# A change to a kernel

A Trainium2 kernel in raw Bass. Each change is traced through the code before it is run; then its result is given, and at the end why.

## The inputs

From the reference program:

~~~python
kernel_name = 'mk_sandwich_d2_jaxref_r8_255d4e'
~~~

The reference program's inputs, by name, type and shape:

~~~text
L0_attn_hidden_states: float32 [2, 1024, 256]
L0_attn_slope_rate: float32 [16, 1, 1]
L0_attn_w_qkv: float32 [6144, 256]
L0_attn_w_gate: float32 [2048, 256]
L0_attn_w_out: float32 [256, 2048]
L0_attn_norm_w: float32 [2048]
L0_ffn_gate_w: float32 [16, 256]
L0_ffn_w_gate_up: float32 [16, 256, 352]
L0_ffn_w_down: float32 [16, 176, 256]
L0_ffn_shared_gate_up: float32 [256, 704]
L0_ffn_shared_down: float32 [352, 256]
L1_attn_Wq: float32 [256, 256]
L1_attn_bq: float32 [256]
L1_attn_Wk: float32 [256, 32]
L1_attn_bk: float32 [32]
L1_attn_Wv: float32 [256, 32]
L1_attn_bv: float32 [32]
L1_attn_Wo: float32 [256, 256]
L1_attn_bo: float32 [256]
L1_ffn_w_gate_up: float32 [2048, 256]
L1_ffn_w_down: float32 [256, 1024]
~~~

## The kernel

This version passes the check below. Parts that the changes do not touch are left out, as marked.

~~~python
import numpy as np
import concourse.bass as bass
from concourse import mybir
from concourse.alu_op_type import AluOpType as ALU
from contextlib import ExitStack
F32 = mybir.dt.float32
F32R = mybir.dt.float32r
BF16 = mybir.dt.bfloat16
I32 = mybir.dt.int32
ACT = mybir.ActivationFunctionType
AX = mybir.AxisListType
P = 128
BATCH, SEQ, HID = 2, 1024, 256
TOK = BATCH * SEQ
TT = TOK // P
# ... lines 16 to 23 left out
DMA = 16
# ... lines 25 to 31 left out
class Scope:
# ... lines 33 to 37 left out
    def __exit__(self, *a):
        numbers = sorted(s.num for s in self.sems)
        while numbers:
# ... lines 41 to 43 left out
            self.nc.gpsimd.sem_clear(range(numbers[0], numbers[0] + n))
            numbers = numbers[n:]
        return self.stack.__exit__(*a)
    def sb(self, name, shape, dt=F32):
        return self.stack.enter_context(self.nc.sbuf_tensor(f"{self.name}_{name}", shape, dt))
    def banks(self, n, first=0):
        return [self.stack.enter_context(self.nc.psum_tensor(f"{self.name}_bank{i}", [P, SEG], F32)) for i in range(n)]
    def sem(self, name):
        self.sems.append(self.stack.enter_context(self.nc.semaphore(f"{self.name}_{name}")))
        return self.sems[-1]
class Chain:
    def __init__(self, eng, sem, base=0):
        self.eng, self.sem, self.base, self.n = eng, sem, base, 0
    def step(self, ins):
        self.n += 1
        ins.then_inc(self.sem, 1)
    def link(self, ins):
        self.step(ins)
        self.wait()
    def wait(self):
        self.eng.wait_ge(self.sem, self.base + self.n)
class Decays:
    def __init__(self, c, keep):
        self.keep = keep
# ... lines 68 to 70 left out
        self.key, self.chunk = c.sb("key_decay", [P, NH]), c.sb("chunk_decay", [P, NH])
        self.slopes_in, self.numbered, self.ready, self.exps, self.masked = (c.sem(n) for n in ("slopes_in", "numbered", "ready", "exps", "masked"))
    def load(self, sp, slope):
        sp.dma_start(self.slopes[:], slope.rearrange("h a b -> (a b) h").broadcast_to([P, NH])).then_inc(self.slopes_in, DMA)
    def pool_start(self, pool):
        ident = self.keep.ident
        numbers = dict(allow_small_or_imprecise_dtypes=True)
        pool.memset(ident[:], 0.0).then_inc(self.numbered, 1)
        pool.iota(self.ages[:], pattern=[[1, P]], base=0, channel_multiplier=-1, **numbers).then_inc(self.numbered, 1)
        pool.iota(self.rows[:], pattern=[[1, P]], base=1, channel_multiplier=0, **numbers).then_inc(self.numbered, 1)
        pool.iota(self.cols[:], pattern=[[0, 1]], base=P - 1, channel_multiplier=-1, **numbers).then_inc(self.numbered, 1)
# ... lines 82 to 84 left out
    def dve_start(self, dve):
# ... lines 86 to 88 left out
        dve.tensor_scalar(self.neg[:], self.slopes[:], -1.0, None, ALU.mult).then_inc(self.ready, 1)
# ... lines 90 to 104 left out
class Norms:
    ROUNDS = SEGS + 2
    def __init__(self, c, keep, tag, y, banks, z_all=None, pool_from=SEGS + 1):
        self.pool_from, self.added, self.z_y_ready = pool_from, c.sem(f"{tag}_added"), c.sem(f"{tag}_z_y")
        self.keep, self.y, self.banks, self.z_all = keep, y, banks, z_all
        sb = lambda n, shape, dt=F32: c.sb(f"{tag}_{n}", shape, dt)
# ... lines 111 to 119 left out
    def tiles(self, a, g):
        return a[:, g * TPS:(g + 1) * TPS, :]
    def span(self, r):
        return slice(0 if r < SEGS and self.y is not None else TPS, 2 * TPS if r >= 1 else TPS)
    def dve_round(self, dve, chain, r, y_wait=None, split=True):
        n = r - self.first
        if r <= SEGS:
            if self.y is not None and 1 <= r < self.pool_from:
                xs = self.tiles(self.keep.x, r - 1)
# ... lines 129 to 145 left out
            dve.tensor_scalar(self.spread[:, at], self.mean_var[:, at, 1], LN_EPS, None, ALU.add).then_inc(self.spread_ready, 1)
        if r >= 2 and split:
            self.dve_low(dve, r - 2)
        if r <= SEGS:
            dve.wait_ge(self.root_ready, n + 1)
            chain.link(dve.reciprocal(self.scale[:, at], self.root[:, at]))
            dve.scalar_tensor_tensor(self.shift[:, at], self.mean_var[:, at, 0], -1.0, self.scale[:, at], ALU.mult, ALU.mult).then_inc(self.affine_ready, 1)
# ... lines 153 to 161 left out
    def dve_low(self, dve, g):
        for k in range(KT):
            dve.wait_ge(self.high, KT * g + k + 1)
            at = slice(g * SEG, (g + 1) * SEG)
            dve.tensor_tensor(self.keep.xT_lo[:, k, at], self.banks[k][:], self.keep.xT_hi[:, k, at].bitcast(F32),
                              ALU.subtract).then_inc(self.low, 1)
    def pool_add(self, pool, r):
        pool.wait_ge(self.z_y_ready, (r - self.pool_from + 1) * TPS)
        xs = self.tiles(self.keep.x, r - 1)
        pool.tensor_tensor(xs, xs, self.z_y[:], ALU.add).then_inc(self.added, 1)
# ... lines 172 to 198 left out
class AttentionOutput:
    def __init__(self, c, keep, y):
        self.keep, self.y = keep, y
# ... lines 202 to 213 left out
    def dve_factor(self, dve, g, banks):
        at = self.columns(g)
        dve.wait_ge(self.sums, g + 1)
        dve.tensor_scalar(self.spread[:, at], banks[0][:, 0:2 * TPS].rearrange("p (t a) -> p t a", a=2)[:, :, 0],
                          1.0 / (NH * HD), RMS_EPS, ALU.mult, ALU.add).then_inc(self.spread_ready, 1)
# ... lines 219 to 240 left out
def linear_attention(nc, keep, x, slope, w_pairs, wout_pairs, norm_w, output, after):
    with Scope(nc, "lin") as c:
# ... lines 243 to 247 left out
        two = lambda n, dt=F32: c.sb(n, [P, 2, SEG], dt)
# ... lines 249 to 255 left out
        sem = c.sem
# ... lines 257 to 434 left out
        def accumulate(dve, t, seg):
            for f in range(KT):
                dve.wait_ge(w_mm, 2 * t + 1 + f)
                part = keep.acc[:, seg, f, :]
                dve.tensor_tensor(part, part, bank[4 + f][:], ALU.add).then_inc(acc_sb, 1)
        def dve_pass(dve, hp, first, last, chain, norms_chain=None):
            for seg in range(SEGS):
# ... lines 442 to 445 left out
                if seg == 0:
# ... lines 447 to 452 left out
                    dve.tensor_scalar(half_norm[:], norm_in[:, two], 0.5, None, ALU.mult).then_inc(heads_sb, 1)
                    dve.wait_ge(heads_sb, hp + 1)
                for a in range(2):
                    dve.wait_ge(q_sb, 2 * t + 1 + a)
                    dve.tensor_tensor(C4(qd[:, a, :]), C4(q[:, a, :]), q_dec[:, a:a + 1, :].broadcast_to([P, TPS, P]),
                                      ALU.mult).then_inc(qd_sb, 1)
                for a in range(2):
                    dve.wait_ge(s_mm, 2 * t + 1 + a)
                    dve.tensor_tensor(C4(st[:, a, :]), C4(bank[2 + a][:]), mask[:, a:a + 1, :].broadcast_to([P, TPS, P]),
                                      ALU.mult).then_inc(st_sb, 1)
# ... lines 463 to 471 left out
                for a in range(2):
                    dve.wait_ge(d_mm, 2 * t + 1 + a)
                    for j in range(n_states(seg)):
# ... lines 475 to 478 left out
                        else:
                            dve.wait_ge(state_sb, states(t, seg, a, j) if j else states(t - 1, seg - 1, a, n_states(seg - 1)))
                            dve.scalar_tensor_tensor(new, state[:, a, j, :], c_dec[:, a:a + 1], grown, ALU.mult, ALU.add).then_inc(state_sb, 1)
# ... lines 482 to 493 left out
        def pool_pass(pool, hp, first):
            for seg in range(SEGS):
                part = keep.squares[:, seg * SEG:(seg + 1) * SEG]
                for a in range(2):
# ... lines 498 to 501 left out
                    pool.tensor_tensor(part, part, sq[:, a, :], ALU.add).then_inc(squares_sb, 1)
# ... lines 503 to 505 left out
        with nc.Block() as block:
            @block.sync
            def _(sp):
                decays.load(sp, slope)
                tiles = x.rearrange("b (t p) f -> p (b t) f", p=P)
                for g in range(SEGS):
                    at = slice(g * TPS, (g + 1) * TPS)
                    sp.dma_start(keep.x[:, at, :], tiles[:, at, :]).then_inc(x_in[g], DMA)
# ... lines 514 to 517 left out
                with sp.Fori(0, PAIRS - 1) as hp:
                    sp.wait_ge(w_lo_done, 2 * hp + 2)
                    sp.dma_start(raw[:], w_pairs[bass.ds(hp + 1, 1)].rearrange("a p k n -> (a p) k n")).then_inc(raw_in, DMA)
                    sp.wait_ge(wo_done, 2 * hp + 2)
                    sp.dma_start(raw_out[:], wout_pairs[bass.ds(hp + 1, 1)].rearrange("a p k n -> (a p) k n")).then_inc(raw_out_in, DMA)
# ... lines 523 to 575 left out
    keep.x = c.sb("x", [P, TT, HID])
    keep.xT_hi = c.sb("xT_hi", [P, KT, TOK], F32R)
    keep.xT_lo = c.sb("xT_lo", [P, KT, TOK], F32R)
    keep.ident = c.sb("ident", [P, P])
# ... lines 580 to 587 left out
class Affine:
    def __init__(self, c, tag, used):
        sb = lambda n, shape, dt=F32: c.sb(f"{tag}_{n}", shape, dt)
# ... lines 591 to 603 left out
    def dve_quick_scale(self, dve, chain, g):
        dve.wait_ge(self.stats_ready, TPS * (g + 1))
        dve.tensor_scalar(self.var[:], self.mean_var[:, :, 1], LN_EPS, None, ALU.add).then_inc(self.spread_ready, 1)
        dve.wait_ge(self.root_ready, 1)
        chain.link(dve.reciprocal(self.scale[:], self.t[:]))
        dve.scalar_tensor_tensor(self.shift[:], self.mean_var[:, :, 0], -1.0, self.scale[:], ALU.mult, ALU.mult).then_inc(self.ready, 1)
# ... lines 610 to 612 left out
    def scale_and_shift(self, eng, chain, g):
# ... lines 614 to 620 left out
        eng.tensor_tensor(self.shift[:], self.t[:], self.scale[:], ALU.mult).then_inc(self.ready, 1)
class AddNorm:
    def __init__(self, c, keep, tag, y, z=None, added=None):
# ... lines 624 to 629 left out
    def dve_apply(self, dve, chain, g):
        if g:
            dve.wait_ge(self.added, g)
        for j in range(TPS):
            last = dve.tensor_scalar(self.z[:, j, :], self.y[:, g * TPS + j, :], self.affine.mean_var[:, j, 0:1], self.affine.scale[:, j:j + 1],
                                     ALU.subtract, ALU.mult)
            chain.step(last) if j + 1 < TPS else last.then_inc(self.z_ready, 1)
# ... lines 637 to 642 left out
    def add(self, eng, g):
        eng.wait_ge(self.z_ready, g + 1)
        xs = self.x[:, g * TPS:(g + 1) * TPS, :]
        eng.tensor_tensor(xs, xs, self.z, ALU.add).then_inc(self.added, 1)
# ... lines 647 to 650 left out
class TurnNorm:
    def __init__(self, c, keep, tag, z):
        self.keep, self.banks, self.z = keep, None, z
# ... lines 654 to 674 left out
    def dve_low(self, dve, g):
        for k in range(KT):
            dve.wait_ge(self.high, KT * g + k + 1)
            at = slice(g * SEG, (g + 1) * SEG)
            dve.tensor_tensor(self.keep.xT_lo[:, k, at], self.banks[k][:], self.keep.xT_hi[:, k, at].bitcast(F32),
                              ALU.subtract).then_inc(self.low, 1)
# ... lines 681 to 704 left out
class Swiglu:
    def __init__(self, nc, c, keep, y, banks, widths, start=0, weights=None, place=None):
        self.start = start
        place = place or c
        self.nc, self.keep, self.y, self.bank, self.widths = nc, keep, y, banks, widths
# ... lines 710 to 712 left out
        self.weights = w = weights or SwigluWeights(c, widths)
# ... lines 714 to 729 left out
    def dve_low(self, dve, j):
        w = self.widths[j]
        for i, cols in enumerate(self.columns(j)):
            dve.wait_ge(self.up_hi, 2 * j + i + 1)
            dve.tensor_tensor(self.w_lo[:, :, cols], self.raw[:, :, cols], self.w_hi[:, :, cols].bitcast(F32), ALU.subtract).then_inc(self.up_lo, 1)
        dve.wait_ge(self.down_hi, j + 1)
        dve.tensor_tensor(self.d_lo[0:w, j, :], self.raw_d[0:w, j, :], self.d_hi[0:w, j, :].bitcast(F32), ALU.subtract).then_inc(self.down_lo, 1)
# ... lines 737 to 767 left out
        for cols, to, sem in zip(self.columns(j), (self.bank[b], self.bank[2 + b]), (self.g_mm, self.u_mm)):
# ... lines 769 to 787 left out
def feed_forward(nc, keep, y, before, turn, fetched, out):
    with Scope(nc, "ffn") as c:
# ... lines 790 to 792 left out
        after = AddNorm(c, keep, "after", y, keep.spare, keep.last_added)
        own, pool_own, stored = c.sem("own"), c.sem("pool_own"), keep.stored
        J = net.J
        with nc.Block() as block:
            @block.sync
            def _(sp):
                for g in range(SEGS):
                    sp.wait_ge(after.added, g + 1)
                    at = slice(g * TPS, (g + 1) * TPS)
                    sp.dma_start(out[:, at, :], keep.x[:, at, :]).then_inc(stored, DMA)
                sp.wait_ge(stored, SEGS * DMA)
# ... lines 804 to 883 left out
NE, TOP, INNER = 16, 2, 176
IH = INNER // 2
SLOT_TILES = (TOP * TOK + NE * (P - 1)) // P
SLOT_TILES += SLOT_TILES % 2
SLOTS = SLOT_TILES * P
class Router:
    def __init__(self, nc, c, keep, banks, place):
        self.nc, self.keep = nc, keep
# ... lines 892 to 897 left out
        self.logits_bank, self.turned_bank, self.ranks_bank, self.tokens_bank = banks
# ... lines 899 to 901 left out
        full = lambda n, dt=F32: c.sb(n, [P, TT, NE], dt)
        self.score = keep.squares[:, 0:TT * NE].rearrange("p (t e) -> p t e", e=NE)
        self.key, self.rest, self.one1, self.one2 = (placed(TT, NE) for _ in range(4))
        self.top, self.total, self.best, self.where = (c.sb(n, [P, TT]) for n in ("top", "total", "best", "where"))
        self.chosen = full("chosen", BF16)
        self.before, self.every = c.sb("before", [P, P], BF16), c.sb("every", [P, P], BF16)
        self.rank_first, self.thresholds = c.sb("rank_first", [P, NE]), c.sb("thresholds", [P, NE])
        self.upto, self.counts_over = c.sb("upto", [P, NE, NE]), c.sb("counts_over", [P, NE, NE])
        self.tiles, self.tiles_to, self.base = (c.sb(n, [P, NE]) for n in ("tiles", "tiles_to", "base"))
        self.tile_no, self.expert_f = c.sb("tile_no", [1, SLOT_TILES]), c.sb("expert_f", [1, SLOT_TILES])
        self.row_i, self.tile_i, self.row_f, self.tile_f = (
            [c.sb(f"{n}{b}", [P, TT], dt) for b in range(2)] for n, dt in (("row_i", I32), ("tile_i", I32), ("row_f", F32), ("tile_f", F32)))
        hot = keep.squares[:].bitcast(BF16).rearrange("p (b t r) -> p b t r", b=2, t=TT)
        self.row_hot = [hot[:, b] for b in range(2)]
# ... lines 916 to 924 stand in the diff
            c.sem(n) for n in ("zeroed", "gate_in", "gate_hi", "gate_lo", "made", "logits_mm", "logits_sb", "logits_T_mm"))
        self.score_in, self.shifted, self.exps, self.chosen_ready, self.ranks = (
            c.sem(n) for n in ("score_in", "shifted", "exps", "chosen_ready", "ranks"))
        self.over_e = lambda a: a.rearrange("p (t o) -> p t o", o=1).broadcast_to([P, TT, NE])
        self.over_t = lambda a: a.rearrange("p (o e) -> p o e", o=1).broadcast_to([P, TT, NE])
# ... lines 930 to 932 left out
    def pool_constants(self, pool):
        made, upto, before = self.made, self.upto, self.before
        iota = lambda out, pattern, base, mult: pool.iota(out, pattern=pattern, base=base, channel_multiplier=mult,
                                                          allow_small_or_imprecise_dtypes=True).then_inc(made, 1)
        iota(self.rank_first[:], [[-1, NE]], NE, 0)
        iota(self.thresholds[:], [[P, NE]], 0, 0)
# ... lines 939 to 950 stand in the diff
                           pattern=[[1, P]], channel_multiplier=-1).then_inc(made, 1)
    def dve_row_one_hot(self, dve, b):
        dve.wait_ge(self.rows_ready, 4)
        row = self.row_f[b][:].rearrange("p (t o) -> p t o", o=1).broadcast_to([P, TT, P])
        number = self.row_no[:].rearrange("p (o r) -> p o r", o=1).broadcast_to([P, TT, P])
        dve.tensor_tensor(self.row_hot[b], row, number, ALU.is_equal).then_inc(self.row_hot_ready, 1)
    def dve_token_one_hot(self, dve, chain, b):
# ... lines 958 to 964 stand in the diff
        pe.wait_ge(self.row_hot_ready, 2)
        pe.wait_ge(self.token_hot_ready, 2)
        for b in range(2):
            for t in range(TT):
                last = pe.matmul(self.tokens_bank[:, 0:2 * SLOT_TILES], self.row_hot[b][:, t, :], self.token_hot[b][:, t, :, :].rearrange("p a s -> p (a s)"),
                                 start=b == 0 and t == 0, stop=b == 1 and t == TT - 1)
# ... lines 971 to 979 stand in the diff
    def dve_gate(self, dve):
        dve.wait_ge(self.gate_hi, 1)
        dve.tensor_tensor(self.g_lo[:], self.gate[:], self.g_hi[:].bitcast(F32), ALU.subtract).then_inc(self.gate_lo, 1)
# ... lines 983 to 1008 left out
    def dve_shift(self, dve, chain):
        score, top = self.score, self.top
        dve.wait_ge(self.score_in, SEGS)
        chain.link(dve.tensor_reduce(top[:], score[:], AX.X, ALU.max))
# ... lines 1013 to 1016 left out
    def dve_scores(self, dve, chain):
        score, top, total = self.score, self.top, self.total
        dve.wait_ge(self.exps, 1)
        chain.link(dve.tensor_reduce(total[:], score[:], AX.X, ALU.add))
        chain.link(dve.reciprocal(top[:], total[:]))
        chain.link(dve.tensor_tensor(score[:], score[:], self.over_e(top[:]), ALU.mult))
    def dve_choose(self, dve, chain, n):
        key, best = self.key, self.best
# ... lines 1025 to 1031 stand in the diff
        if n == 0:
            chain.link(dve.scalar_tensor_tensor(self.rest[:], one[:], -2.0, self.score[:], ALU.mult, ALU.add))
        else:
            dve.tensor_tensor(self.chosen[:], self.one1[:], self.one2[:], ALU.add).then_inc(self.chosen_ready, 1)
# ... lines 1036 to 1042 stand in the diff
        for t in range(TT - 1):
            later = TT - 1 - t
            last = pe.matmul(bank[:, (t + 1) * NE:TT * NE].rearrange("p (t e) -> p t e", e=NE), every[:],
                             chosen[:, t:t + 1, :].broadcast_to([P, later, NE]), start=False, stop=t == TT - 2, skip_group_check=True)
        last.then_inc(self.ranks, 1)
    def dve_slots(self, dve, chain):
        counts_over, tiles, tiles_to, base, rest, key, where = (
            self.counts_over, self.tiles, self.tiles_to, self.base, self.rest, self.key, self.where)
        dve.wait_ge(self.ranks, 1)
        per = lambda a: a.rearrange("p (e o) -> p e o", o=1).broadcast_to([P, NE, NE])
        along = lambda a: a.rearrange("p (o e) -> p o e", o=1).broadcast_to([P, NE, NE])
        chain.link(dve.tensor_copy(base[:], self.ranks_bank[:, TT * NE:TT * NE + NE]))
        chain.link(dve.tensor_tensor(counts_over[:], per(base[:]), along(self.thresholds[:]), ALU.is_gt))
        chain.link(dve.tensor_reduce(tiles[:], counts_over[:], AX.X, ALU.add))
        chain.link(dve.tensor_tensor(counts_over[:], self.upto[:], along(tiles[:]), ALU.mult))
        chain.link(dve.tensor_reduce(tiles_to[:], counts_over[:], AX.X, ALU.add))
# ... lines 1059 to 1061 left out
        for b, (one, slot) in enumerate(((self.one1, self.keep.slot1), (self.one2, self.keep.slot2))):
# ... lines 1063 to 1069 left out
    def dve_tiles(self, dve, chain):
        ends = self.tiles_to[0:1, :].rearrange("p (o e) -> p o e", o=1).broadcast_to([1, SLOT_TILES, NE])
        numbers = self.tile_no[:].rearrange("p (i o) -> p i o", o=1).broadcast_to([1, SLOT_TILES, NE])
# ... lines 1073 to 1079 left out
def close_attention_and_route(nc, keep, y, output, norms, w_up, w_down, gate_w, tokens_x, expert_up):
    with Scope(nc, "route") as c:
        bank = c.banks(8)
        normed = norms.z_all
        keep.spare = norms.z_y[:]
# ... lines 1085 to 1087 left out
        stored, own = c.sem("stored"), c.sem("own")
# ... lines 1089 to 1091 left out
        with nc.Block() as block:
            @block.sync
            def _(sp):
# ... lines 1095 to 1098 left out
                tiles = tokens_x.rearrange("(t p) f -> p t f", p=P)
                for g in range(SEGS):
                    sp.wait_ge(norms.z_x_ready, g + 1)
                    at = slice(g * TPS, (g + 1) * TPS)
                    sp.dma_start(tiles[:, at, :], normed[:, at, :]).then_inc(stored, DMA)
                sp.wait_ge(stored, SEGS * DMA)
# ... lines 1105 to 1189 left out
def experts(nc, keep, w_down, tokens_x, sorted_y):
    with Scope(nc, "experts") as c:
# ... lines 1192 to 1194 left out
        def tiles(count, width):
            start = used[0]
            used[0] += count * width
            return [place[:, start + b * width:start + (b + 1) * width] for b in range(count)]
        X = 4
        xs, xT, silu, h, hT, ys = tiles(X, HID), tiles(2, KT * P), tiles(2, INNER), tiles(2, INNER), tiles(2, 2 * P), tiles(X, HID)
        xT = [a.rearrange("p (k t) -> p k t", k=KT) for a in xT]
# ... lines 1202 to 1228 stand in the diff
                    return pe.value_load(keep.expert_of[0:1, i:i + 1], min_val=0, max_val=NE - 1)
                def turn_x(i):
                    b = i % 2
                    pe.wait_ge(xs_in[i % X], (i // X + 1) * DMA)
                    if i >= 2:
                        pe.wait_ge(xT_sb, i - 1)
                    for f in range(KT):
                        done = pe.transpose(bank[b][:, f * P:(f + 1) * P], xs[i % X][:, f * P:(f + 1) * P], keep.ident[:])
                    done.then_inc(x_turned, 1)
                def up_product(i, e):
# ... lines 1239 to 1242 left out
                    for f in range(KT):
                        done = pe.matmul(bank[2 + b][:, 0:2 * INNER], xT[b][:, f, :], up[:, bass.ds(e, 1), f, :].rearrange("p a f -> p (a f)"),
# ... lines 1245 to 1254 left out
                def down_product(i, e):
                    b = i % 2
                    pe.wait_ge(hT_sb, i + 1)
                    if i >= 2:
                        pe.wait_ge(ys_sb, i - 1)
# ... lines 1260 to 1281 left out
            def _(act):
                def copy_x(i):
                    act.wait_ge(x_turned, i + 1)
# ... lines 1285 to 1295 left out
            def _(dve):
                for i in range(N + 2):
                    if 1 <= i <= N:
# ... lines 1299 to 1303 left out
                    if i < N:
                        dve.wait_ge(silu_sb, i + 1)
                        if i >= 2:
                            dve.wait_ge(h_turned, i - 1)
                        dve.tensor_tensor(h[i % 2][:], silu[i % 2][:], bank[2 + i % 2][:, INNER:2 * INNER], ALU.mult).then_inc(h_sb, 1)
                    if i >= 2:
# ... lines 1310 to 1322 stand in the diff
    keep.stored, keep.last_added = c.sem("stored"), c.sem("last_added")
def lay_out_moe(gate_w, w_gate_up, w_down):
    return {"gw": np.ascontiguousarray(gate_w.reshape(NE, KT, P).transpose(2, 1, 0)),
            "wgu": np.ascontiguousarray(w_gate_up.reshape(NE, KT, P, 2 * INNER).transpose(0, 2, 1, 3)),
            "wdn": np.ascontiguousarray(w_down.reshape(NE, 2, IH, HID).transpose(0, 2, 1, 3))}
WH, WD, WG, WIN = 16, 16, 2, 32
REP = WH // WG
STEP = WIN // 2
USED = SEQ // WIN * STEP + STEP
WPAIRS = SEQ // WIN // 2
GD = WG * WD
RR = REP // 4
class WindowWeights:
    def __init__(self, c):
        sb = c.sb
# ... lines 1338 to 1341 left out
        self.zero, self.arrived, self.split_hi, self.split_lo = (c.sem(n) for n in ("wkv_zero", "win_arrived", "win_split_hi", "win_split_lo"))
    def sp_load(self, sp, w):
# ... lines 1344 to 1350 left out
        for to, source in loads:
            sp.dma_start(to, source).then_inc(self.arrived, DMA)
    def pool_zero(self, pool):
        pool.memset(self.wkv[:], 0.0).then_inc(self.zero, 1)
    def act_high(self, act):
        act.wait_ge(self.arrived, self.loads * DMA)
        act.activation(self.wkv_hi[:], self.wkv[:], ACT.Copy).then_inc(self.split_hi, 1)
        act.activation(self.wq_hi[:], self.wq[:], ACT.Copy).then_inc(self.split_hi, 1)
    def dve_low(self, dve):
        for n, (whole, hi, lo) in enumerate(((self.wkv, self.wkv_hi, self.wkv_lo), (self.wq, self.wq_hi, self.wq_lo))):
            dve.wait_ge(self.split_hi, n + 1)
            dve.tensor_tensor(lo[:], whole[:], hi[:].bitcast(F32), ALU.subtract).then_inc(self.split_lo, 1)
# ... lines 1363 to 1365 left out
class GroupNorm:
    def __init__(self, c, tag, keep, y, tiles, z, turned, power, by_tile=False, by_dve=()):
        self.keep, self.y, self.tiles, self.n, self.power = keep, y, tiles, len(tiles), power
        self.by_tile, self.by_dve = by_tile, by_dve
        sb = lambda n, shape: c.sb(f"{tag}_{n}", shape)
# ... lines 1371 to 1383 left out
    def dve_known(self, dve, chain, k):
# ... lines 1385 to 1388 left out
        dve.tensor_scalar(self.spread[k][:], self.mean_var[k][:, :, 1], LN_EPS, None, ALU.add).then_inc(self.known[k], 1)
    def pool_scale(self, pool, chain, k):
        pool.wait_ge(self.known[k], self.n)
        chain.step(pool.tensor_scalar(self.minus[k][:], self.mean_var[k][:, :, 0], -1.0, None, ALU.mult))
        pool.wait_ge(self.known[k], self.n + 1)
        pool.tensor_tensor(self.scale[k][:], self.spread[k][:], self.power[:, 0:self.n], ALU.pow).then_inc(self.affine_ready[k], 1)
        pool.wait_ge(self.affine_ready[k], 1)
        chain.wait()
        pool.tensor_tensor(self.shift[k][:], self.minus[k][:], self.scale[k][:], ALU.mult).then_inc(self.affine_ready[k], 1)
    def dve_apply(self, dve, k, tiles, done):
        dve.wait_ge(self.affine_ready[k], 1)
        for i in tiles:
            dve.tensor_scalar(self.part(k, i), self.source(k)[:, self.tiles[i], :], self.mean_var[k][:, i, 0:1], self.scale[k][:, i:i + 1],
                              ALU.subtract, ALU.mult).then_inc(done, 1)
# ... lines 1403 to 1407 left out
    def add(self, eng):
        eng.wait_ge(self.z_ready["y"], self.n)
        for first in range(0, self.n, TPS):
            count = min(TPS, self.n - first)
            xs = self.keep.x[:, self.tiles[first]:self.tiles[first] + count, :]
            eng.tensor_tensor(xs, xs, self.z["y"][first // TPS][:, 0:count, :], ALU.add).then_inc(self.added, 1)
# ... lines 1414 to 1421 left out
    def dve_x_by_tile(self, dve, chain):
        for i in range(self.n + 1):
            if i < self.n:
                dve.wait_ge(self.z_ready["y"], i + 1)
                xs = self.keep.x[:, self.tiles[i], :]
                dve.tensor_tensor(xs, xs, self.part("y", i), ALU.add).then_inc(self.added, 1)
# ... lines 1428 to 1462 left out
    def dve_low(self, dve, banks):
        at, _ = self.columns()
        for k in range(KT):
            dve.wait_ge(self.high, k + 1)
            dve.tensor_tensor(self.keep.xT_lo[:, k, at], banks[k][:], self.keep.xT_hi[:, k, at].bitcast(F32), ALU.subtract).then_inc(self.low, 1)
# ... lines 1468 to 1471 left out
def combine_and_norm(nc, keep, sorted_y, y, window, w):
    keep.sorted_y = sorted_y
def window_attention(nc, keep, y, weights, before, turn, fetched, w):
    with Scope(nc, "tail") as c:
        sb = c.sb
        sorted_y, spare = keep.sorted_y, keep.spare
        q3 = sb("q3", [P, RR, WPAIRS, 4, WIN])
# ... lines 1479 to 1481 left out
            net = Swiglu(nc, c, keep, y, bank, SHARED, SHARED_EARLY, keep.shared, c_h)
            net.split_before = True
        oP = sb("oP", [P, BATCH, RR, WPAIRS * 2 * WIN])
# ... lines 1485 to 1491 stand in the diff
        used = [GroupNorm(c, f"used{b}", keep, y, list(range(b * PER_BATCH, b * PER_BATCH + USED_TILES)), z, True, power, b == 0, (2, 3) if b == 0 else ()) for b in range(BATCH)]
        rest = [GroupNorm(c, f"rest{b}", keep, y, list(range(b * PER_BATCH + USED_TILES, (b + 1) * PER_BATCH)), z, False, power) for b in range(BATCH)]
# ... lines 1494 to 1499 stand in the diff
        kvT = keep.squares[0:2 * GD, 0:BATCH * USED].rearrange("p (b t) -> p b t", b=BATCH)
        q2 = sb("q2", [P, REP, WPAIRS * WIN])
        k2 = sb("k2", [P, 2, WG, WPAIRS * WIN])
        VS = 2 * GD + 2 * WG
        v2 = sb("v2", [P, BATCH, WPAIRS, VS])
        vdup = oP[:, 1].rearrange("p r n -> p (r n)").rearrange("p (m h g k) -> p m h g k", m=WPAIRS, h=2, g=WG)
        less, prob = ([a[:, x, :] for x in range(2)] for a in (net.silu, net.h))
        pT, raw_o = [sb(f"pT{x}", [P, SEG])[:] for x in range(2)], [sb(f"raw_o{x}", [P, 4, VS])[:] for x in range(2)]
        most, inv = ([sb(f"{n}{x}", [P, SEG // WIN]) for x in range(2)] for n in ("most", "inv"))
        o = [sb(f"o{x}", [P, 4 * 2 * GD])[:] for x in range(2)]
        k_zero, v_zero, v_one, vdup_sb, oP_sb = (c.sem(n) for n in ("k_zero", "v_zero", "v_one", "vdup", "oP"))
# ... lines 1511 to 1524 left out
        def arranged(n, part):
            b, rr = n // RR, n % RR
            return (q3[rows(b, 0, 2), rr, PARTS[part]].rearrange("p m r q -> p r m q"),
                    q2[rows(b, 0, 2), rr * 4:rr * 4 + 4, :].rearrange("p r (m q) -> p r m q", q=WIN)[:, :, PARTS[part], :])
        def move_q(eng, b, rr, rs):
            eng.wait_ge(q_sb, 2 * (b * RR + rr) + 2)
            for r in rs:
                for half in range(2):
                    eng.dma_start(q2[rows(b, half), rr * 4 + r, :],
                                  qT[r * GD:(r + 1) * GD, b, rr, half * STEP:half * STEP + WPAIRS * WIN]).then_inc(q_moved[b * RR + rr], DMA)
        def value_blocks(b):
            for half in range(2):
                for g in range(WG):
                    at = (half * WG + g) * WIN
                    col = half * GD + g * WD
                    yield (v2[at:at + WIN, b, :, col:col + WD],
                           v_bank[b][at:at + WIN, :].rearrange("p (m n) -> p m n", n=GD)[:, :, g * WD:(g + 1) * WD])
# ... lines 1542 to 1550 stand in the diff
                            at = b * 2 * GD + half * GD + g * WD
                            sp.dma_start(k2[at:at + WD, half, g, :], kvT[g * WD:(g + 1) * WD, b, half * STEP:half * STEP + WPAIRS * WIN]).then_inc(k_moved[b], DMA)
                    for rr in range(RR):
                        move_q(sp, b, rr, (0, 1) if b == rr == 0 else range(4))
                sp.wait_ge(taken, TT)
# ... lines 1556 to 1561 left out
            @block.gpsimd
            def _(pool):
                chain = Chain(pool, pool_own)
                weights.pool_zero(pool)
# ... lines 1566 to 1589 stand in the diff
                    pool.wait_ge(inv_sb, n + 1)
                    if n >= 2:
                        pool.wait_ge(oP_sb, n - 1)
                    pool.tensor_tensor(o[n % 2].rearrange("p (j i d) -> p j i d", j=4, d=WD), raw_o[n % 2][:, :, 0:2 * GD].rearrange("p j (i d) -> p j i d", d=WD),
                                       inv[n % 2][:].rearrange("p (j i o) -> p j i o", j=4, o=1).broadcast_to([P, 4, 2 * WG, WD]), ALU.mult).then_inc(o_sb, 1)
                    if n == 1:
                        c1.pool_scale(pool, chain, "y")
                    if n == 2:
                        c0.add(pool)
                    if n == 6:
                        c1.add(pool)
# ... lines 1601 to 1605 left out
            def _(dve):
                chain = Chain(dve, own)
                (a, b), (c0, c1) = used, rest
                def weigh(group, *places):
                    for i in places:
                        t = group.tiles[i]
# ... lines 1612 to 1618 stand in the diff
                        group.dve_stats(dve, chain, "y", i)
                def arrange(n, part):
# ... lines 1621 to 1639 stand in the diff
                a.dve_apply(dve, "x", a.by_dve, a.z_dve)
                net.dve_step(dve, chain, *STEPS[5])
                weigh(b, 0, 1)
                a.dve_low(dve, turned)
                a.dve_low_tail(dve, tail_bank[0])
                weigh(b, 2, 3, 4)
# ... lines 1646 to 1649 left out
                for i in range(NJ + 7):
                    if i < NJ:
# ... lines 1652 to 1654 left out
                        dve.tensor_reduce(most[x][:], scores, AX.X, ALU.max).then_inc(most_sb, 1)
# ... lines 1656 to 1676 left out
                    if 4 <= i < NJ + 4:
# ... lines 1678 to 1681 left out
                        dve.reciprocal(inv[n % 2][:].rearrange("p (j i) -> p j i", j=4), raw_o[n % 2][:, :, 2 * GD:VS]).then_inc(inv_sb, 1)
                    if 5 <= i < NJ + 5:
# ... lines 1684 to 1688 left out
                        dve.transpose(oP[:, bb, rr, mq * 4 * 2 * WIN:(mq + 1) * 4 * 2 * WIN], o[n % 2]).then_inc(oP_sb, 1)
# ... lines 1690 to 1692 left out
                    if 7 <= i and JOBS[i - 7][1] == RR - 1:
# ... lines 1694 to 1697 left out
                        dve.tensor_tensor(y[:, 2 * t:2 * t + 2, :], bank[5][:].rearrange("p (a f) -> p a f", a=2),
                                          bo[:].rearrange("p (o f) -> p o f", o=1).broadcast_to([P, 2, HID]), ALU.add).then_inc(y_sb, 1)
# ... lines 1700 to 1705 left out
            def _(act):
                (a, b), (c0, c1) = used, rest
                def take_kv(b):
                    for n in range(2):
                        act.wait_ge(kv_mm, 2 * b + n + 1)
                        act.activation(kvT[:, b, n * HALF:(n + 1) * HALF], kv_bank[b][n][0:2 * GD, 0:HALF], ACT.Identity, bias=bkv[:, 0:1]).then_inc(kv_sb, 1)
# ... lines 1712 to 1725 left out
                def values(b):
                    act.wait_ge(v_one, 2 * WG)
# ... lines 1728 to 1756 left out
                for i in range(NJ + 4):
# ... lines 1758 to 1771 left out
                    if i < NJ:
# ... lines 1773 to 1775 left out
                        act.activation(prob[i % 2], less[i % 2], ACT.Exp, scale=float(WD) ** -0.5).then_inc(prob_sb, 1)
# ... lines 1777 to 1806 left out
            def _(pe):
# ... lines 1808 to 1813 left out
                def project_kv(b):
                    pe.wait_ge(used[b].low, KT + 1)
                    pe.wait_ge(weights.split_lo, 2)
# ... lines 1817 to 1916 left out
    keep = Keep()
# ... lines 1918 to 1936 left out
                before, turn = AddNorm(c_window, keep, "before", y), TurnNorm(c_window, keep, "turn", c_window.sb("turn_z", [P, TPS, HID])[:])
# ... lines 1938 to 1940 left out
def kernel(L0_attn_hidden_states, L0_attn_slope_rate, L0_attn_w_qkv, L0_attn_w_gate, L0_attn_w_out, L0_attn_norm_w,
# ... lines 1942 to 1958 left out
    tokens_x = nc.dram_tensor("tokens_x", (TOK, HID), F32).ap()
    sorted_y = nc.dram_tensor("sorted_y", (SLOTS, HID), F32).ap()
    build_program(nc, a, out, tokens_x, sorted_y)
    return run_bass_kernel_spmd(nc, [arrays], core_ids=[0]).results[0]["out"]
~~~

## The check

Each version is built for the chip and then run in the instruction-level simulator with its race detector on. The run must end, and the outputs must be finite and agree with the reference within bounds. A version can fail by a data race, a semaphore race, a deadlock, NaN or inf, wrong values, a read of memory that it has not written, or a refusal by the build. The simulator fills memory that was never written with NaN and refuses most reads of bytes that still belong to an earlier tile. The race detector takes semaphore waits and drains, with what follows from them, as order. Queue order serves between TensorE's matmuls and transposes, except in the row-tile case below; on another engine it does not order a compute instruction's write after an earlier compute instruction's read, whatever the distance. It also counts as data races, when nothing orders them, two engines on one PSUM bank and 32-partition quadrant, reads included; two matmuls from different row tiles of one tiling mode into one bank and quadrant; and two Pool instructions in which different Q7 cores both read or both write the same 16 partitions, the cores being counted from each operand's start partition. A wait on an engine's compute instruction covers its earlier compute instructions. Most reads of SBUF or PSUM bytes last written under another tensor's name are refused, padding included.

## Change 1, to the kernel above

~~~diff
--- before.py
+++ after.py
@@ -916,9 +916,10 @@
         self.tile_hot = placed(TT, SLOT_TILES)
         self.passed = self.tile_hot.rearrange("p a b -> p (a b)").rearrange("p (s e) -> p s e", e=NE)[0:1]
         self.token_hot = [c.sb(f"token_hot{b}", [P, TT, 2, SLOT_TILES], BF16) for b in range(2)]
-        self.row_no, self.slot_tile_no, self.token_tile_no, self.part_no = (
-            c.sb(n, shape) for n, shape in (("row_no", [P, P]), ("slot_tile_no", [P, SLOT_TILES]), ("token_tile_no", [P, TT]), ("part_no", [P, 1])))
-        self.token_f = c.sb("token_f", [P, SLOT_TILES])
+        self.row_no, self.slot_tile_no, self.part_no = (
+            c.sb(n, shape) for n, shape in (("row_no", [P, P]), ("slot_tile_no", [P, SLOT_TILES]), ("part_no", [P, 1])))
+        self.place_tile_no = [c.sb(f"place_tile_no{b}", [P, TT]) for b in range(TOP)]
+        self.token_f = self.key.rearrange("p t e -> p (t e)")[:, 0:SLOT_TILES]
         self.rows_ready, self.row_hot_ready, self.token_hot_ready, self.tokens_mm = (
             c.sem(n) for n in ("rows", "row_hot", "token_hot", "tokens_mm"))
         self.zeroed, self.gate_in, self.gate_hi, self.gate_lo, self.made, self.logits_mm, self.logits_sb, self.logits_T_mm = (
@@ -939,12 +940,13 @@
         iota(self.tile_no[:], [[1, SLOT_TILES]], 0, 0)
         iota(self.row_no[:], [[1, P]], 0, 0)
         iota(self.slot_tile_no[:], [[1, SLOT_TILES]], 0, 0)
-        iota(self.token_tile_no[:], [[1, TT]], 0, 0)
+        for b in range(TOP):
+            iota(self.place_tile_no[b][:], [[1, TT]], (b - TOP) * TT, 0)
         iota(self.part_no[:], [[0, 1]], 0, 1)
         pool.memset(upto[:], 1.0).then_inc(made, 1)
         pool.memset(before[:], 1.0).then_inc(made, 1)
         pool.memset(self.every[:], 1.0).then_inc(made, 1)
-        pool.wait_ge(made, 10)
+        pool.wait_ge(made, 11)
         pool.affine_select(out=upto[:], in_=upto[:], compare_op=ALU.is_ge, fill=0.0, base=0,
                            pattern=[[1, NE], [-1, NE]], channel_multiplier=0).then_inc(made, 1)
         pool.affine_select(out=before[:], in_=before[:], compare_op=ALU.is_gt, fill=0.0, base=0,
@@ -958,7 +960,7 @@
         tiles = lambda a: a.rearrange("p (t o) -> p t o", o=1).broadcast_to([P, TT, SLOT_TILES])
         number = self.slot_tile_no[:].rearrange("p (o s) -> p o s", o=1).broadcast_to([P, TT, SLOT_TILES])
         chain.link(dve.tensor_tensor(self.tile_hot[:], tiles(self.tile_f[b][:]), number, ALU.is_equal))
-        chain.step(dve.tensor_tensor(self.token_hot[b][:, :, 0, :], self.tile_hot[:], tiles(self.token_tile_no[:]), ALU.mult))
+        chain.step(dve.tensor_tensor(self.token_hot[b][:, :, 0, :], self.tile_hot[:], tiles(self.place_tile_no[b][:]), ALU.mult))
         chain.wait()
         dve.tensor_scalar(self.token_hot[b][:, :, 1, :], self.tile_hot[:], self.part_no[:, 0:1], None, ALU.mult).then_inc(self.token_hot_ready, 1)
     def pe_tokens(self, pe):
@@ -971,9 +973,11 @@
         last.then_inc(self.tokens_mm, 1)
     def dve_tokens(self, dve, chain):
         dve.wait_ge(self.tokens_mm, 1)
-        chain.link(dve.tensor_scalar(self.token_f[:], self.tokens_bank[:, 0:SLOT_TILES], float(P), None, ALU.mult))
-        chain.link(dve.tensor_tensor(self.token_f[:], self.token_f[:], self.tokens_bank[:, SLOT_TILES:2 * SLOT_TILES], ALU.add))
-        chain.link(dve.tensor_copy(self.keep.slot_token[:], self.token_f[:]))
+        chain.link(dve.tensor_scalar(self.token_f, self.tokens_bank[:, 0:SLOT_TILES], float(P), None, ALU.mult))
+        chain.link(dve.tensor_tensor(self.token_f, self.token_f, self.tokens_bank[:, SLOT_TILES:2 * SLOT_TILES], ALU.add))
+        chain.link(dve.tensor_scalar(self.token_f, self.token_f, float(TOP * TOK), None, ALU.add))
+        chain.link(dve.tensor_copy(self.keep.slot_place[:], self.token_f))
+        chain.link(dve.tensor_scalar(self.keep.slot_token[:], self.keep.slot_place[:], TOK - 1, None, ALU.bitwise_and))
     def act_gate(self, act):
         act.wait_ge(self.gate_in, DMA)
         act.activation(self.g_hi[:], self.gate[:], ACT.Copy).then_inc(self.gate_hi, 1)
@@ -1025,7 +1029,7 @@
         left, one, weight = ((self.score, self.one1, self.keep.weight1), (self.rest, self.one2, self.keep.weight2))[n]
         chain.link(dve.tensor_reduce(weight[:], left[:], AX.X, ALU.max))
         chain.link(dve.tensor_tensor(key[:], left[:], self.over_e(weight[:]), ALU.is_equal))
-        dve.wait_ge(self.made, 12)
+        dve.wait_ge(self.made, 13)
         chain.link(dve.tensor_tensor(key[:], key[:], self.over_t(self.rank_first[:]), ALU.mult))
         chain.link(dve.tensor_reduce(best[:], key[:], AX.X, ALU.max))
         chain.link(dve.tensor_tensor(one[:], key[:], self.over_e(best[:]), ALU.is_equal))
@@ -1036,7 +1040,7 @@
     def pe_ranks(self, pe):
         chosen, every, bank = self.chosen, self.every, self.ranks_bank
         pe.wait_ge(self.chosen_ready, 1)
-        pe.wait_ge(self.made, 12)
+        pe.wait_ge(self.made, 13)
         for t in range(TT):
             pe.matmul(bank[:, TT * NE:TT * NE + NE], every[:], chosen[:, t, :], start=t == 0, stop=t == TT - 1, skip_group_check=True)
         pe.matmul(bank[:, 0:TT * NE], self.before[:], chosen[:].rearrange("p t e -> p (t e)"), start=False, stop=False, skip_group_check=True)
@@ -1202,27 +1206,31 @@
         hT = [a[0:IH, :].rearrange("p (i t) -> p i t", i=2) for a in hT]
         bank = c.banks(8)
         down_in = c.sem("down_in")
-        xs_in, stored = keep.xs_in, [c.sem(f"stored{b}") for b in range(X)]
+        xs_in, stored = keep.xs_in, keep.scattered
         x_turned, xT_sb, gu_mm, silu_sb, h_sb, h_turned, hT_sb, y_mm, ys_sb = (
             c.sem(n) for n in ("x_turned", "xT", "gu_mm", "silu", "h", "h_turned", "hT", "y_mm", "ys"))
-        N = SLOT_TILES
+        N, BEHIND = SLOT_TILES, 6
         with nc.Block() as block:
             @block.sync
             def _(sp):
                 for e in range(NE):
                     sp.dma_start(down_w[:, e], w_down[e]).then_inc(down_in, DMA)
-                for i in range(N):
-                    sp.wait_ge(ys_sb, i + 1)
-                    sp.dma_start(sorted_y[i * P:(i + 1) * P, :], ys[i % X][:]).then_inc(stored[i % X], DMA)
-                for b in range(X):
-                    sp.wait_ge(stored[b], len(range(b, N, X)) * DMA)
+                sp.wait_ge(stored, N * DMA)
             @block.gpsimd
             def _(pool):
-                for i in range(N):
-                    if i >= X:
-                        pool.wait_ge(x_turned, i - X + 1)
-                    pool.indirect_dma_start(out=xs[i % X][:], out_offset=None, in_=tokens_x,
-                                            in_offset=bass.IndirectOffsetOnAxis(ap=keep.slot_token[:, i:i + 1], axis=0)).then_inc(xs_in[i % X], DMA)
+                for i in range(N + BEHIND):
+                    if i < N:
+                        if i >= X:
+                            pool.wait_ge(x_turned, i - X + 1)
+                        pool.indirect_dma_start(out=xs[i % X][:], out_offset=None, in_=tokens_x,
+                                                in_offset=bass.IndirectOffsetOnAxis(ap=keep.slot_token[:, i:i + 1], axis=0)).then_inc(xs_in[i % X], DMA)
+                    if i >= BEHIND:
+                        n = i - BEHIND
+                        pool.wait_ge(ys_sb, n + 1)
+                        if n:
+                            pool.wait_ge(stored, n * DMA)
+                        pool.indirect_dma_start(out=sorted_y, out_offset=bass.IndirectOffsetOnAxis(ap=keep.slot_place[:, n:n + 1], axis=0),
+                                                in_=ys[n % X][:], in_offset=None).then_inc(stored, DMA)
             @block.tensor
             def _(pe):
                 def expert(i):
@@ -1310,13 +1318,14 @@
                         n = i - 2
                         dve.wait_ge(y_mm, n + 1)
                         if n >= X:
-                            dve.wait_ge(stored[n % X], n // X * DMA)
+                            dve.wait_ge(stored, (n - X + 1) * DMA)
                         dve.tensor_copy(ys[n % X][:], bank[6 + n % 2][:, 0:HID]).then_inc(ys_sb, 1)
 def moe_keep(keep, c):
     keep.weight1, keep.weight2 = c.sb("weight1", [P, TT]), c.sb("weight2", [P, TT])
     keep.slot1, keep.slot2 = c.sb("slot1", [P, TT], I32), c.sb("slot2", [P, TT], I32)
     keep.expert_of = c.sb("expert_of", [1, SLOT_TILES], I32)
-    keep.slot_token = c.sb("slot_token", [P, SLOT_TILES], I32)
+    keep.slot_token, keep.slot_place = c.sb("slot_token", [P, SLOT_TILES], I32), c.sb("slot_place", [P, SLOT_TILES], I32)
+    keep.scattered = c.sem("scattered")
     keep.arrived = [c.sem(f"arrived{t}") for t in range(TT)]
     keep.xs_in = [c.sem(f"xs_in{b}") for b in range(4)]
     keep.k_moved = [c.sem(f"k_moved{b}") for b in range(BATCH)]
@@ -1485,7 +1494,7 @@
         own, pool_own, taken = c.sem("own"), c.sem("pool_own"), c.sem("taken")
         turned = bank[6:8]
         turn.banks = turned
-        RING, AHEAD = 8, 3
+        RING, FIRST, LATER = 8, 5, 13
         got = keep.acc[:].rearrange("p s k t -> p (s k t)").rearrange("p (b r f) -> p b r f", b=2, r=RING)
         z = {"y": [spare, before.z[:, 0:1, :]], "x": [turn.z, before.z[:, 1:2, :]]}
         power, powered, table = sb("power", [P, USED_TILES]), c.sem("powered"), sb("table", [P, 1])
@@ -1494,6 +1503,12 @@
         ORDER = [t for group in used + rest for t in group.tiles]
         STEPS = [(g, j) for g in range(SHARED_EARLY, SEGS) for j in range(net.J)]
         arrived = keep.arrived
+        chosen_y = sorted_y[0:TOP * TOK, :].rearrange("(x t p) f -> p x t f", x=TOP, p=P)
+        def load_y(sp, numbers):
+            for n in numbers:
+                if n >= RING:
+                    sp.wait_ge(taken, n - RING + 1)
+                sp.dma_start(got[:, :, n % RING, :], chosen_y[:, :, ORDER[n], :]).then_inc(arrived[ORDER[n]], DMA)
         wq_hi, wq_lo, wkv_hi, wkv_lo = weights.wq_hi, weights.wq_lo, weights.wkv_hi, weights.wkv_lo
         wo, bo, bq, bkv = weights.wo, weights.bo, weights.bq, weights.bkv
         qT = sb("qT", [P, BATCH, RR, USED])
@@ -1542,9 +1557,13 @@
         with nc.Block() as block:
             @block.sync
             def _(sp):
+                load_y(sp, range(FIRST))
                 weights.sp_load(sp, w)
+                load_y(sp, range(FIRST, LATER))
                 sp.wait_ge(k_zero, 1)
                 for b in range(BATCH):
+                    if b:
+                        load_y(sp, range(LATER, TT))
                     sp.wait_ge(kv_sb, 2 * b + 2)
                     for half in range(2):
                         for g in range(WG):
@@ -1566,24 +1585,18 @@
                 for norm in (before, turn):
                     pool.memset(norm.affine.power[:], -0.5).then_inc(norm.affine.powered, 1)
                 pool.memset(power[:], -0.5).then_inc(powered, 1)
+                pool.memset(k2[:], 0.0).then_inc(k_zero, 1)
+                pool.memset(v2[:], 0.0).then_inc(v_zero, 1)
+                pool.wait_ge(v_zero, 1)
+                for i in range(2 * WG):
+                    pool.memset(v2[i * WIN:(i + 1) * WIN, :, :, 2 * GD + i:2 * GD + i + 1], 1.0).then_inc(v_one, 1)
+                pool.wait_ge(v_one, 2 * WG)
                 pool.wait_ge(powered, 1)
                 (a, b), (c0, c1) = used, rest
-                for n, t in enumerate(ORDER):
-                    if n >= RING:
-                        pool.wait_ge(taken, n - RING + 1)
-                    if n >= AHEAD:
-                        pool.wait_ge(arrived[ORDER[n - AHEAD]], 2 * DMA)
-                    for x, slot in enumerate((keep.slot1, keep.slot2)):
-                        pool.indirect_dma_start(out=got[:, x, n % RING, :], out_offset=None, in_=sorted_y,
-                                                in_offset=bass.IndirectOffsetOnAxis(ap=slot[:, t:t + 1], axis=0)).then_inc(arrived[t], DMA)
-                    if n == 6:
-                        a.pool_scale(pool, chain, "y")
-                    if n == 8:
-                        a.pool_scale(pool, chain, "x")
-                    if n == 11:
-                        b.pool_scale(pool, chain, "y")
-                    if n == 13:
-                        b.pool_scale(pool, chain, "x")
+                a.pool_scale(pool, chain, "y")
+                a.pool_scale(pool, chain, "x")
+                b.pool_scale(pool, chain, "y")
+                b.pool_scale(pool, chain, "x")
                 c0.pool_scale(pool, chain, "y")
                 for n in range(NJ):
                     pool.wait_ge(raw_o_sb, n + 1)
@@ -1612,7 +1625,7 @@
                         n = ORDER.index(t)
                         if t // TPS >= SHARED_EARLY:
                             dve.wait_ge(net.y_sb, 2 * (t // TPS - SHARED_EARLY + 1))
-                        dve.wait_ge(arrived[t], 2 * DMA)
+                        dve.wait_ge(arrived[t], DMA)
                         chain.link(dve.scalar_tensor_tensor(y[:, t, :], got[:, 0, n % RING, :], keep.weight1[:, t:t + 1], y[:, t, :], ALU.mult, ALU.add))
                         dve.scalar_tensor_tensor(y[:, t, :], got[:, 1, n % RING, :], keep.weight2[:, t:t + 1], y[:, t, :], ALU.mult, ALU.add).then_inc(taken, 1)
                         dve.wait_ge(taken, n + 1)
@@ -1621,19 +1634,14 @@
                     dve.wait_ge(q_moved[n], 8 * DMA)
                     to, source = arranged(n, part)
                     dve.tensor_copy(to, source).then_inc(q3_sb[n], 1)
-                dve.memset(k2[:], 0.0).then_inc(k_zero, 1)
-                dve.memset(v2[:], 0.0).then_inc(v_zero, 1)
-                dve.wait_ge(v_zero, 1)
-                for i in range(2 * WG):
-                    dve.memset(v2[i * WIN:(i + 1) * WIN, :, :, 2 * GD + i:2 * GD + i + 1], 1.0).then_inc(v_one, 1)
                 net.dve_step(dve, chain, *STEPS[0])
+                weigh(a, 0)
                 net.dve_step(dve, chain, *STEPS[1])
-                weigh(a, 0, 1)
-                weights.dve_low(dve)
-                weigh(a, 2)
+                weigh(a, 1, 2)
                 net.dve_step(dve, chain, *STEPS[2])
                 weigh(a, 3, 4)
                 a.dve_known(dve, chain, "y")
+                weights.dve_low(dve)
                 net.dve_step(dve, chain, *STEPS[3])
                 a.dve_x_by_tile(dve, chain)
                 net.dve_step(dve, chain, *STEPS[4])
~~~

### Trace

1. The diff, in order:
 - Router names: `token_tile_no` becomes two `place_tile_no` tiles [P, 16]. `token_f` becomes the first 48 columns of `key`.
 - `pool_constants`: two iotas with bases -32 and -16. The count before the affine selects goes from 10 to 11.
 - `dve_token_one_hot`: the multiplier is `place_tile_no[b]`.
 - `dve_tokens`: an add of 4096, a copy to `slot_place`, and a `bitwise_and` with 2047 into `slot_token`.
 - `dve_choose`, `pe_ranks`: `made` 12 becomes 13.
 - `experts`: SP stores become Pool scatters into `sorted_y`, on one semaphore `keep.scattered`. DVE waits on it.
 - `moe_keep`: `slot_place` and `scattered` are added.
 - Window: SP loads `got` by plain DMA (`load_y`). Pool loses its gathers and gains the `k2`/`v2` memsets. `arrived` counts 16 rather than 32.
 - DVE: `weigh` and `weights.dve_low` are moved, and the memsets are removed.

2. The `made` count. The iotas are rank_first, thresholds, tile_no, row_no, slot_tile_no, two place_tile_no and part_no, which is 8. Three memsets give 11, so `wait_ge(made, 11)` matches. Two affine selects give 13, matching both changed waits. A left-out wait at a lower number could only be judged from its own line.

3. The numbers. `SLOT_TILES` is (4096 + 2032) // 128 = 47, made even to 48, so SLOTS = 6144. For b=0, t=0 the factor is -32. Times 128 plus p plus 4096 gives p. For b=0, t=15: -17 * 128 + 4096 = 1920, plus p. For b=1, t=0: -16 * 128 + 4096 = 2048, plus p. For b=1, t=15, p=127: 4095. The factors (at most 32 in size) and p (at most 127) are exact in BF16, and every fp32 sum is exact. An unused slot gets 0 + 0 + 4096, which is inside 6144 rows. The 4096 choices therefore map one to one onto rows 0..4095.

4. `slot_token` is place & 2047. 2048 + t * 128 + p gives t * 128 + p, and 4096 gives token 0, so all gather indices are valid. Is the immediate safe? Input and output are both I32 tiles. The Trainium skill's page "DVE: scalar operands, raw-bit mode, write accounting and state across instructions" says an immediate in bit-vector mode is a raw 32-bit pattern, so the Python integer `TOK - 1` has to be encoded as an integer. The builder's encoding of it is not printed. Nothing printed makes it a float, unlike the neighbouring `float(...)` operands. This remains a small risk, not a finding.

5. `token_f` over `key`. `key` has 256 columns and the slice takes 48. The same rearrange form is used on `tile_hot` for `passed`, so the view is well formed. Can the new write race with earlier DVE reads of `key` in `dve_slots`? `dve_tokens` first waits on `tokens_mm`. PE raises that after `pe.wait_ge(self.token_hot_ready, 2)`. That increment is DVE's own, and it is issued after the slot computation whose tile numbers it consumes. A wait on a DVE instruction covers earlier ones, so the write is ordered. Each following step in `dve_tokens` is a `chain.link`, which orders the in-place updates.

6. The scatter loop, N=48, BEHIND=6. Trips 0..3 gather freely. Trip 4 waits `x_turned` 1. Trip 6 gathers tile 6 after `x_turned` 3, then scatters tile 0 after `ys_sb` 1 with no `stored` wait. Trip 7 scatters tile 1 after `stored` 16. Trip 30 gathers tile 30 after `x_turned` 27 and scatters tile 24 after `ys_sb` 25 and `stored` 384. Trip 53 scatters tile 47 after `ys_sb` 48 and `stored` 752. SP ends on 768 = 48 * 16.

7. Can Pool block itself? Before scatter n, gathers up to n+6 are issued and scatters up to n-1 are issued. `ys` tile m needs `stored` (m-3) * 16, so `ys` up to tile n+3 can be made. DVE writes `ys` n in its trip n+2, which also wants `silu_sb` n+3, the silu of tile n+2, whose gather is issued. Gather n+6 wants `x_turned` n+3, the turn of tile n+2, which needs nothing beyond those tiles. PE's loop order is left out. The printed functions index at most a few tiles ahead, and six are available. No cycle shows.

8. One semaphore for a stream of DMAs: can partial increments of two DMAs meet one wait? Scatter n is issued only after `stored` reaches n * 16, so one is in flight at a time. DVE's wait at n=4 is 16, exactly scatter 0 complete, and at n=47 it is 704, scatter 43, the last user of `ys[3]`. Slot reuse is ordered.

9. Duplicate indices. Unused slots of one DMA all write row 4096, and "DMA: Bandwidth & Descriptors" warns that a repeated row keeps one writer's data. Across DMAs the serial wait orders them. Is row 4096 read? `sorted_y[0:TOP * TOK, :]` ends at row 4095, so its content does not matter. The data is finite, being token 0 through an expert.

10. `load_y`. The source `chosen_y[:, :, t, :]` is [128, 2, 256], and row x * 2048 + t * 128 + p matches step 3. The destination `got[:, :, r, :]` is the same shape. `acc` holds 4 * 2 * 512 = 4096 values and got needs 2 * 8 * 256 = 4096. One DMA fills both halves, so `arrived[t]` reaches 16, matching `dve.wait_ge(arrived[t], DMA)`. Both operands keep partitions in dim 0. The DRAM rows were completed before SP passed its 768 wait in the experts block; code between the blocks is left out.

11. Ring order on SP. Loads 0..4 wait for nothing and 5..7 for no `taken`. Load 8 waits `taken` 1 and load 12 waits `taken` 5. `taken` rises after the second read of the slot, with the first read linked before it. Those five need weigh(a, 0..4), all loaded. Loads 13..15 wait `taken` 6, 7, 8, which weigh(b, 0..2) supplies from loads 5..7.

12. Deadlock around `k_zero`. Pool raises it with no dependence on SP except anything in left-out lines. SP at b=0 waits `kv_sb` 2 and the q results of batch 0 before loads 13..15, which belong to `c1`. Group b uses only loads 5..9 and c0 uses 10..12. Where DVE weighs `c1` is left out. Batch 0's printed inputs come from group a alone, so no printed line ties them to `c1`.

13. Pool memsets. `v2[:]` is zeroed and `wait_ge(v_zero, 1)` follows. The ones start at partitions 0, 32, 64, 96, where core 0 writes partitions owned by cores 2, 4 and 6 in the zeroing. The wait orders that, and it covers `k2` too. The four writes are mutually disjoint, and `wait_ge(v_one, 2 * WG)` = 4 precedes `pool_scale`. SP waits `k_zero` 1, and ACT waits `v_one` 4 before `values`. The totals are unchanged.

14. Pool scale order stays a y, a x, b y, b x, c0 y. Each waits on `known`, which DVE raises without needing a later Pool step. The dropped Pool waits on `arrived` guarded only the gathers.

15. DVE order. weigh(a, 0) after STEPS[0] concerns t=0, segment 0. With `SHARED_EARLY` at 1 or more it needs no `y_sb`. The name `SHARED_EARLY` and the list `range(SHARED_EARLY, SEGS)` suggest this, but its value is left out. weigh(a, 3, 4) keeps its place. `weights.dve_low` moves ahead of STEPS[3], still before `a.dve_low`. `project_kv` waits for `used[b].low` before `split_lo`, so PE is not held earlier. SP issues the weight loads after five waitless loads, so ACT's `act_high` is fed.

16. Space changes by a few hundred bytes per partition: `slot_place` adds 192 and `token_f` drops 192.

17. Weighing. No fault is established. The riskiest new access is the scatter with repeated index 4096: across DMAs `pool.wait_ge(stored, n * DMA)` orders it, and the slice ending at `TOP * TOK` leaves the row unread. The residual risks are the integer immediate and SP's position against DVE's left-out weighing of `c1`. The forecast is that the version passes.

Verdict before the run: it passes the check (chance of passing: 80 in 100).

### Result

The version passed the check.

## Why change 1 passed

A near version failed with a data race:

~~~text
RaceCondition: Single-core race (core 0)
WRITE(sorted_y) without proper synchronization with prior op WRITE(sorted_y) that updates experts_stored0 to 48, but this WRITE only waited on experts_stored0 >= 32. Both are SDMA packets (numbered per (queue, engine) ring, over the whole run, in the order their producers registered them): prior is packets on SWDGE queue 0 (qPoolDynamic) engines 6,7,8,9,10,11,12,13,14,15 (#23 on engine 0); current is packets on SWDGE queue 0 (qPoolDynamic) engines 2,3,4,5,6,7,8,9,10,11,12,13,14,15 (#27 on engine 0): the two DMAs spray these bytes over their engines differently (or the simulator does not know w [cut]
[cut]
~~~

From that version to this one (the hunks that bear on the fault; one other is left out):

~~~diff
--- before.py
+++ after.py
@@ -1207,5 +1207,5 @@
         bank = c.banks(8)
         down_in = c.sem("down_in")
-        xs_in, stored = keep.xs_in, [c.sem(f"stored{b}") for b in range(X)]
+        xs_in, stored = keep.xs_in, keep.scattered
         x_turned, xT_sb, gu_mm, silu_sb, h_sb, h_turned, hT_sb, y_mm, ys_sb = (
             c.sem(n) for n in ("x_turned", "xT", "gu_mm", "silu", "h", "h_turned", "hT", "y_mm", "ys"))
@@ -1216,6 +1216,5 @@
                 for e in range(NE):
                     sp.dma_start(down_w[:, e], w_down[e]).then_inc(down_in, DMA)
-                for b in range(X):
-                    sp.wait_ge(stored[b], len(range(b, N, X)) * DMA)
+                sp.wait_ge(stored, N * DMA)
             @block.gpsimd
             def _(pool):
@@ -1229,6 +1228,8 @@
                         n = i - BEHIND
                         pool.wait_ge(ys_sb, n + 1)
+                        if n:
+                            pool.wait_ge(stored, n * DMA)
                         pool.indirect_dma_start(out=sorted_y, out_offset=bass.IndirectOffsetOnAxis(ap=keep.slot_place[:, n:n + 1], axis=0),
-                                                in_=ys[n % X][:], in_offset=None).then_inc(stored[n % X], DMA)
+                                                in_=ys[n % X][:], in_offset=None).then_inc(stored, DMA)
             @block.tensor
             def _(pe):
@@ -1318,5 +1319,5 @@
                         dve.wait_ge(y_mm, n + 1)
                         if n >= X:
-                            dve.wait_ge(stored[n % X], n // X * DMA)
+                            dve.wait_ge(stored, (n - X + 1) * DMA)
                         dve.tensor_copy(ys[n % X][:], bank[6 + n % 2][:, 0:HID]).then_inc(ys_sb, 1)
 def moe_keep(keep, c):
@@ -1325,4 +1326,5 @@
     keep.expert_of = c.sb("expert_of", [1, SLOT_TILES], I32)
     keep.slot_token, keep.slot_place = c.sb("slot_token", [P, SLOT_TILES], I32), c.sb("slot_place", [P, SLOT_TILES], I32)
+    keep.scattered = c.sem("scattered")
     keep.arrived = [c.sem(f"arrived{t}") for t in range(TT)]
     keep.xs_in = [c.sem(f"xs_in{b}") for b in range(4)]
~~~

The place most easily broken is the new scatter into `sorted_y`. `dve_tokens` gives every unused slot the place 4096 in `slot_place`, so scatters of different tiles write the same DRAM row. The scatters are separate DMAs, and issuing them from one engine does not order them: the Trainium skill's DMA page says that two DMAs through the same engine are not ordered, and that only the full completion increment is. What orders them is `if n: pool.wait_ge(stored, n * DMA)`, with one semaphore `keep.scattered` for all of them. Scatter n is issued only when the n before it have landed.

The near version had `stored[n % X]` and no Pool wait. Its message gives a WRITE/WRITE pair on `sorted_y`: the prior raises `experts_stored0` to 48, which is scatter 8, and the current had waited only for 32. That 32 comes through `ys_sb` from DVE's wait for `ys` tile 8, so the current is likely scatter 9, 10 or 11; DVE's wait before tile 12 would give 48. The shared bytes are likely row 4096, since real places are distinct.

No printed line reads that row, because `sorted_y[0:TOP * TOK, :]` stops at 4095. The wait therefore satisfies the checker's rule on the repeated row; the effect of its absence on a chip is not run.

The trace in hindsight. The forecast was right. Steps 8 and 9 decided it: one scatter in flight, repeated row 4096 ordered by the serial wait and never loaded.

Step 16 is false: "a few hundred bytes per partition". `slot_place` adds 48 * 4 = 192, `token_f` drops 192, and two `place_tile_no` tiles replace one `token_tile_no`, adding 16 * 4 = 64. The net is 64 bytes.

The other counts hold on recount, among them 13 for `made`, 768 for SP, 704 for `ys` tile 47 and places 0 to 4095.

The pass settles, for the simulator, the open doubts on the integer immediate of `bitwise_and` (step 4), PE's left-out loop order (7), DVE's left-out weighing of `c1` (12) and the unprinted value of `SHARED_EARLY` (15). Steps 7, 12 and 15 rested on left-out lines.

To carry over. When ordered row stores become indirect scatters, list the indices that different DMAs share, padding slots included, and check that each scatter waits for the full completion of the earlier ones that share one; a semaphore per buffer slot, waited for at the reuse of that slot, leaves the scatters in between unordered.
